# A change to a kernel

A Trainium2 kernel in raw Bass. Each change is traced through the code before it is run; then its result is given, and at the end why.

## The inputs

From the reference program:

~~~python
kernel_name = 'mk_early_fusion_d1_tok_img768_r4_0cab35'
~~~

The reference program's inputs, by name, type and shape:

~~~text
x: float32 [4, 3, 96, 96]
txt: float32 [4, 512, 192]
L0_tok_W: float32 [192, 768]
L0_tok_b: float32 [192]
L0_tok_class_token: float32 [1, 192]
L0_tok_pos_embedding: float32 [37, 192]
L0_attn_w_qkv: float32 [192, 576]
L0_attn_b_qkv: float32 [576]
L0_attn_w_out: float32 [192, 192]
L0_attn_b_out: float32 [192]
L0_attn_w_mem: float32 [192, 192]
L0_attn_b_mem: float32 [192]
L0_attn_memory: float32 [1, 64, 192]
L0_ffn_router_w: float32 [8, 192]
L0_ffn_w1: float32 [8, 192, 768]
L0_ffn_w2: float32 [8, 768, 192]
~~~

## The kernel

This version passes the check below. Parts that the changes do not touch are left out, as marked.

~~~python
from contextlib import ExitStack
import concourse.bass as bass
from concourse import mybir
from concourse.alu_op_type import AluOpType as ALU
F32 = mybir.dt.float32
BF16 = mybir.dt.bfloat16
U32 = mybir.dt.uint32
I32 = mybir.dt.int32
F32R = mybir.dt.float32r
ACT = mybir.ActivationFunctionType
AX = mybir.AxisListType.X
P = 128
B = 4
D = 192
DL = D - P
H, HD = 12, 16
NPATCH = 36
NIMG = NPATCH + 1
NTXT = 512
T = NIMG + NTXT
TT = 5
NT = B * TT
PD = 768
PC = PD // P
MEM = 64
GH = 4
G = H // GH
KQ = 6 * HD
KM = KQ + 4
KEYS = 5 * P
SIDE = 64
# ... lines 32 to 34 left out
VW = 32
NE, DFF, TOPK = 8, 768, 2
FC = DFF // P
SLOT_TILES = (B * T * TOPK + NE * (P - 1)) // P
EXP_TILES = (B * T + P - 1) // P
EPS = 1e-5
GUESS, NEWTON = float(0x5f3759df), 3
NROWS = B * T + P
HOTS = 10
STEP = 1.5 * P * 2.0 ** 23
# ... lines 45 to 51 stand in the diff
C_PREF = 3 * P
C_TAU = C_PREF + NE
C_K = C_TAU + SLOT_TILES
C_VALID = C_K + EXP_TILES
C_SEL = C_VALID + NT
C_ROW = C_SEL + NIMG
# ... lines 58 to 63 stand in the diff
CHUNKS = [(e, w) for e in range(NE) for w in WEIGHTS]
A_HIGH, A_LOW, B_BOTH, W2 = 0, DFF, 2 * DFF, 3 * DFF
EW = W2 + FC * 2 * D
EARLY = 11
# ... lines 68 to 84 stand in the diff
        return 0.34 * (2 if s[1] % TT == TT - 1 else 1)
    return SPAN.get(s[0])
def needs(s):
    kind, i = s[0], s[1]
    batch = G * NC * TT
    if kind == "ln1":
        return [("refined", 0 if i < TT else 1)]
# ... lines 92 to 106 stand in the diff
        return [("moments", NT - 1)]
    if kind == "max":
        return [("loaded", i)]
    if kind == "negmax":
        return [("max", i, TT - 1, 2)] + ([("maxT", i - 2)] if i >= 2 else [])
    if kind == "maxT":
# ... lines 113 to 125 left out
    if kind == "whi":
        return [("landed", i)]
    before = {"attT": "att", "proj": "attT", "ln2": "rstd", "ln2T": "ln2", "router": "ln2T"}
    if kind == "rstd":
        return [("proj", i * TT + TT - 1)]
    if kind == "ln2":
        return [("rstd", i // TT)]
    return [(before[kind], i)] if kind in before else []
class Clocks:
# ... lines 135 to 141 stand in the diff
    def ready(self, s):
        when = 0.0
        for k in needs(s):
            if k not in self.at:
                return None
            if not (s[0] == "score" and k[0] == "value"):
                when = max(when, self.at[k])
        return when
    def idle(self, s):
        when, i = self.ready(s), s[1]
# ... lines 152 to 158 stand in the diff
        return max(0.0, when - self.now["PE"]) + (MODE if (s[0] == "value") != self.columns else 0.0)
    def issue(self, s):
        kind, i, at, on = s[0], s[1], self.at, self.on
        when, end, done = self.ready(s), None, None
        if span(s) is not None:
            ring = kind not in ("score", "value")
            if ring:
                slot = self.jobs % R
                self.jobs += 1
                when = max(when, self.free[slot])
            end = on("PE", span(s) + (MODE if (kind == "value") != self.columns else 0.0), when) + LAG
            self.columns = kind == "value"
            at[s] = end
        if kind == "img":
            done = on("DVE", 0.4, end)
        elif kind == "moments":
            at[s] = on("DVE", 0.55)
        elif kind == "first":
            at[("refined", 1)] = on("DVE", 3.4)
        elif kind in ("ln1", "ln2"):
            at[s] = on("DVE", 0.4, when) + 0.05
            if kind == "ln2":
                on("SP", 1.4, at[s])
        elif kind in ("xT", "attT", "ln2T"):
# ... lines 183 to 195 stand in the diff
        elif kind == "load":
            at[s] = on("SP", 5.5, when)
            at[("loaded", i * G + s[2])] = at[s] + 2.3
        elif kind == "max":
            done = on("DVE", 0.61 if s[2] < TT - 1 or s[3] < 2 else 0.4, end) + 0.05
        elif kind == "negmax":
            at[s] = on("DVE", 0.66, when) + 0.08
        elif kind == "maxT":
            done = on("ACT", 1.25, end)
# ... lines 205 to 209 left out
        elif kind == "norm":
            done = on("DVE", 0.6, end)
            if s[2]:
                at[("att", i)] = on("DVE", 0.38) + 0.05
        elif kind == "proj":
            done = on("DVE", 0.36, end) + 0.05
            at[s] = on("DVE", 0.65)
        elif kind == "rstd":
            at[s] = on("DVE", 3.4, when)
        elif kind == "router":
            done = on("DVE", 0.2, end)
        elif kind == "whi":
            on("ACT", (0.81, 1.62, 1.15)[i % 3], when)
        elif kind == "wload":
            at[("landed", i)] = on("SP", 0.5, when) + 5.0
        if done is not None and span(s) is not None and kind not in ("score", "value"):
# ... lines 226 to 236 stand in the diff
        ([("attT", b * TT + t - 1)] if 1 <= t <= TT else []) +
        ([("proj", b * TT + t - 2)] if 2 <= t else []))]
    gate = lambda b: [("rstd", b)] + [s for t in range(TT + 2) for s in (
        ([("ln2", b * TT + t)] if t < TT else []) +
        ([("ln2T", b * TT + t - 1)] if 1 <= t <= TT else []) +
        ([("router", b * TT + t - 2)] if 2 <= t else []))]
    units, NG = TT * NC, B * G
    scores, values, images, maxes, rest, loads, weights = streams = [[] for _ in range(7)]
    def spread(stream, stages, start, end):
        cost = [WORK.get(s[0], 0.1) for s in stages]
        done = 0.0
# ... lines 248 to 264 left out
    maxes.sort(key=lambda z: z[0])
    for b in range(B):
        at = b * G * units
# ... lines 268 to 277 left out
    while any(h < len(x) for h, x in zip(head, streams)):
# ... lines 279 to 282 left out
        _, _, n, s = min(choice)
# ... lines 284 to 288 left out
    take = lambda n: [("whi", k) for _, k in zip(range(n), late)]
    for s in merge(B - 1) + gate(B - 1):
        order.append(s)
        tile = s[1] % TT
        if s[0] == "attT":
            order += take(1 if tile < TT - 1 else 4)
        elif s[0] == "ln2T" and tile != TT - 2:
            order += take(1 if tile < TT - 1 else 2)
# ... lines 297 to 307 stand in the diff
            drains.append((who, count[who]))
    return place, drains
PLACE, DRAINS = ring_plan()
def build(nc, a, out):
    ctx = ExitStack()
    sb = lambda name, shape, dt=F32: ctx.enter_context(nc.sbuf_tensor(name, shape, dt))
    sem = lambda name: ctx.enter_context(nc.semaphore(name))
    with ctx:
        cst = sb("cst", [P, C_N])
        ident, tri, ones = cst[:, C_ID:C_ID + P], cst[:, C_TRI:C_TRI + P], cst[:, C_ONE:C_ONE + P]
        identb = sb("identb", [P, P], BF16)
# ... lines 319 to 337 left out
        mv = sb("mv", [P, NT, 2])
# ... lines 339 to 343 left out
        xT = [sb("xT_a", [P, 2, P]), sb("xT_b", [DL + 1, 2, P])]
        logit = sb("logit", [P, NT, NE])
        koffb = sb("koffb", [KM - KQ, KEYS], BF16)
        with ExitStack() as first:
            fsb = lambda name, shape: first.enter_context(nc.sbuf_tensor(name, shape, F32))
# ... lines 349 to 352 left out
            wmem = [fsb("wmem_a", [P, D]), fsb("wmem_b", [DL + 1, D])]
            memT = [fsb("memT_a", [P, MEM]), fsb("memT_b", [DL + 1, MEM])]
            koff = fsb("koff", [KM - KQ, KEYS])
            wqkv = [fsb("wqkv_a", [P, 3 * D]), fsb("wqkv_b", [DL + 1, 3 * D])]
# ... lines 357 to 360 left out
        both = sb("both", [P, NT, NE])
# ... lines 362 to 366 left out
        keep = sb("keep", [P, NE, NT])
# ... lines 368 to 374 left out
        end = sb("end", [P, NE])
# ... lines 376 to 390 left out
        with ExitStack() as attention:
            asb = lambda name, shape, dt=F32: attention.enter_context(nc.sbuf_tensor(name, shape, dt))
            qst, kst, val = [], [], []
            for sl in range(2):
                qst.append(asb(f"qst{sl}", [P, H, T], BF16))
# ... lines 396 to 404 stand in the diff
            mt = asb("mt", [P, 2, TT, GH, 2])
            mp = asb("mp", [P, 2, TT, GH, 4], BF16)
            mrow = asb("mrow", [MROW + 8, T], BF16)
            pr = asb("pr", [P, PB, 2, 2 * QC])
            oT.append(asb("oT1", [P, G, 2, T]))
            rec = asb("rec", [P, 2, G, GH])
            prod = asb("prod", [P, 2, G, GH, HD])
            att = asb("att", [P, 2, D])
# ... lines 413 to 415 left out
        rings = ctx.enter_context(nc.psum_tensor("rings", [P, R, 512], F32))
        ring = [rings[:, i, :] for i in range(R)]
        swap = nc.dram_tensor("parts_transposed", (B, 2 * D, 3, KEYS), BF16, kind="Internal").ap()
        xrow = nc.dram_tensor("normalised", (NROWS, 2 * P), F32, kind="Internal").ap()
        ld_cst, ld_img, ld_first, ld_txt, ld_qkv, ld_mem, ld_out = (sem(n) for n in (
            "ld_cst", "ld_img", "ld_first_txt", "ld_txt", "ld_qkv", "ld_mem", "ld_out"))
        ld_w = [sem(f"ld_weights_up{e}") for e in range(NE)]
        ld_w2 = [sem(f"ld_weights_down{e}") for e in range(NE)]
        s_whi, s_wlo = sem("s_weights_high"), sem("s_weights_low")
        s_hst, s_xst = sem("s_residual_stored"), sem("s_normalised_stored")
        s_ring = sem("s_ring")
        s_dr = {"A": sem("s_drain_act"), "D": sem("s_drain_dve")}
# ... lines 428 to 436 stand in the diff
        s_neg = sem("s_neg")
        s_mrow = sem("s_mrow")
        s_moff = sem("s_moff")
        s_score, s_exp, s_value, s_keep = sem("s_score"), sem("s_exp"), sem("s_value"), sem("s_keep")
        s_att = sem("s_att")
        s_ln2 = sem("s_ln2")
        s_shift, s_p = sem("s_shift"), sem("s_p")
        s_hot = sem("s_hot")
        s_onehot = sem("s_onehot")
        s_list = sem("s_list")
        s_route, s_gates = sem("s_route"), sem("s_gates")
        s_half = sem("s_y_half")
        s_xh = sem("s_slot_xT_high")
        s_x = [sem("s_slot_x_even"), sem("s_slot_x_odd")]
        s_mx, s_mxT = sem("s_slot_xT_ps"), sem("s_slot_xT")
        s_h, s_g, s_hTp = sem("s_hidden"), sem("s_gelu"), sem("s_hiddenT_ps")
        s_hThi, s_hT = sem("s_hiddenT_high"), sem("s_hiddenT")
# ... lines 454 to 460 stand in the diff
            k = PLACE[key] - R
            if k >= 0:
                who, n = DRAINS[k]
                eng.wait_ge(s_dr[who], n)
        def job_done(eng, key):
            eng.wait_ge(s_ring, PLACE[key] + 1)
        def drained(eng, key):
            who, n = DRAINS[PLACE[key]]
            eng.wait_ge(s_dr[who], n)
        def expert_part(k):
            e, w = CHUNKS[k]
            blocks = wts[:, e, W2:EW].rearrange("p (x l d) -> p x l d", l=2, d=D)
# ... lines 473 to 480 stand in the diff
            sp.dma_start(cst[:], a["cst"]).then_inc(ld_cst, 16)
            def load(dst, src, done):
                sp.dma_start(dst[0][:], a[src][0:P, :]).then_inc(done, 16)
                sp.dma_start(dst[1][:], a[src][P:P + dst[1].shape[0], :]).then_inc(done, 16)
            def load_text(b, done):
                sp.dma_start(h_all[:, b * TT:b * TT + TT - 1, :],
                             a["txt"][b].rearrange("(t p) d -> p t d", p=P)).then_inc(done, 16)
            sp.dma_start(koff[:], a["koff"]).then_inc(ld_mem, 16)
            load(memT, "memT", ld_mem)
# ... lines 490 to 494 left out
            load(wout, "wout", ld_out)
            load(wr, "wr", ld_out)
            sp.wait_ge(ld_cst, 16)
            for dst, width, done in ((out, D, s_hst), (xrow, 2 * P, s_xst)):
                sp.dma_start(dst[B * T:NROWS, :], cst[:, 0:width]).then_inc(done, 16)
            sp.wait_ge(s_koff, 1)
            for sl in range(2):
                sp.dma_start(kst[sl][KQ:KM, :, :],
                             koffb[:].rearrange("p (o k) -> p o k", o=1).to_broadcast([KM - KQ, H, KEYS])).then_inc(s_koffst, 16)
# ... lines 504 to 510 stand in the diff
                    sp.wait_ge(s_swap, 16 * (b + 1))
                    if b >= 2:
                        sp.wait_ge(s_score, (b - 1) * G * NC * TT)
                    if b >= 1:
                        sp.wait_ge(s_load[j], 16 * 2 * 6 * b)
                    for dst, row0, cols, which in ((qst, 0, T, Q_PARTS), (kst, D, KEYS, K_PARTS)):
                        heads = slice(j * GH, (j + 1) * GH)
                        src = swap[b, row0:row0 + D].rearrange("(h d) s t -> d h s t", d=HD)
                        for k, part in enumerate(which):
                            sp.dma_start(dst[b % 2][k * HD:(k + 1) * HD, heads, :],
                                         src[:, heads, part, 0:cols]).then_inc(s_load[j], 16)
                elif s[0] == "maxT":
                    g = s[1]
                    sp.wait_ge(s_mrow, g + 1)
# ... lines 525 to 527 left out
                elif s[0] == "ln2":
                    i = s[1]
                    b, t = divmod(i, TT)
                    n = rows_of(t)
                    r = b * T + (NIMG + t * P if t < TT - 1 else 0)
                    sp.wait_ge(s_ln2, i + 1)
                    sp.dma_start(out[r:r + n, :], h_all[0:n, i, :]).then_inc(s_hst, 16)
                    sp.dma_start(xrow[r:r + n, 0:D], xn[0:n, i, :]).then_inc(s_xst, 16)
                    sp.dma_start(xrow[r:r + n, D:2 * P], xn[0:n, i, P:D]).then_inc(s_xst, 16)
                elif s[0] == "wload":
                    k = s[1]
# ... lines 539 to 545 stand in the diff
                    elif k == EARLY:
                        sp.wait_ge(s_value, B * G * NC * TT)
                    elif k == 3 * (NE - 2) + 2:
                        job_done(sp, ("attT", NT - 1, 0))
                    raw = expert_part(k)
                    if w == "w1b":
                        for dst in raw:
                            sp.dma_start(dst.bitcast(F32), a["w1"][P:D, e * DFF:(e + 1) * DFF]).then_inc(ld_w[e], 16)
                    elif w == "w1a":
                        sp.dma_start(raw[1].bitcast(F32), a["w1"][0:P, e * DFF:(e + 1) * DFF]).then_inc(ld_w[e], 16)
                    else:
                        sp.dma_start(raw[1].bitcast(F32), a["w2"][:, e * FC * D:(e + 1) * FC * D].rearrange(
                            "p (x d) -> p x d", d=D)).then_inc(ld_w2[e], 16)
        @block.gpsimd
        def _(pool):
# ... lines 561 to 567 stand in the diff
                pool.wait_ge(s_const, k + 1)
            steps = [0]
            def link(ins):
                steps[0] += 1
                ins.then_inc(s_pchain, 1)
                pool.wait_ge(s_pchain, steps[0])
            def low_part(k):
                e, w = CHUNKS[k]
                high, low = expert_part(k)
                pool.wait_ge(s_whi, k + 1)
                if w == "w1b":
                    high = stage[DL:P, e % 2, 0:DFF]
                for x in range(3):
                    part = slice(x * DFF // 3, (x + 1) * DFF // 3) if w != "w2" else slice(x * FC // 3, (x + 1) * FC // 3)
                    at_part = (slice(None), part) if w != "w2" else (slice(None), part, slice(None))
# ... lines 583 to 602 stand in the diff
            def gather(i):
                pool.indirect_dma_start(
                    out=mx_in[:, i % 2, :], out_offset=None, in_=xrow,
                    in_offset=bass.IndirectOffsetOnAxis(ap=row[:, i:i + 1], axis=0)).then_inc(s_x[i % 2], 16)
# ... lines 607 to 627 left out
        def _(act):
            def transposed(dst, key, buf, n):
                job_done(act, key)
                act.activation(dst[0][:, buf, 0:n], bank(key)[:, 0:n], ACT.Copy)
                act.activation(dst[1][0:DL, buf, 0:n], bank(key)[0:DL, P:P + n], ACT.Copy).then_inc(s_dr["A"], 1)
            act.dma_start(tokw[:], a["tokw"]).then_inc(ld_img, 16)
            act.dma_start(patchT[:], a["patchT"]).then_inc(ld_img, 16)
            act.dma_start(clsb[:], a["clsb"]).then_inc(ld_img, 16)
# ... lines 636 to 673 stand in the diff
                    job_done(act, s + (0,))
                    if b >= 2:
# ... lines 676 to 686 stand in the diff
                    if g >= 1:
                        act.wait_ge(s_moff, 16 * GH * g)
                    for r in (0, MROW):
                        ins = act.activation(mrow[r:r + 8, :], bank(s + (0,))[:].bitcast(BF16)[r:r + 8, 0:T], ACT.Copy)
                    ins.then_inc(s_dr["A"], 1)
                    act.wait_ge(s_dr["A"], DRAINS[PLACE[s + (0,)]][1])
                    act.sem_inc(s_mrow, 1)
# ... lines 694 to 699 left out
                elif kind == "keep":
# ... lines 701 to 706 left out
                    act.activation(oT[b % 2][:, g % G, :, q * QC:(q + 1) * QC],
                                   psO[:, 0:2 * QC].rearrange("p (l q) -> p l q", l=2), ACT.Copy).then_inc(s_keep, 1)
# ... lines 709 to 712 left out
                elif kind == "whi":
                    k = s[1]
                    e, w = CHUNKS[k]
                    high, low = expert_part(k)
# ... lines 717 to 720 left out
                    if w == "w1b":
# ... lines 722 to 724 left out
                        act.activation(high, high.bitcast(F32), ACT.Copy).then_inc(s_whi, 1)
                    else:
                        act.activation(high, low.bitcast(F32), ACT.Copy).then_inc(s_whi, 1)
# ... lines 728 to 731 left out
            def high(i, cur):
                act.wait_ge(s_hTp, i + 1)
                act.wait_ge(s_y, i - 1) if not isinstance(i, int) or i >= 2 else None
                for half in range(2):
                    act.activation(hTh[:, cur, half * W:(half + 1) * W], ring[1 + half][:, 0:W], ACT.Copy).then_inc(s_hThi, 1)
            def result(i, cur):
                act.wait_ge(s_ysum, i + 1)
                act.wait_ge(s_acc, 16 * i - 16) if not isinstance(i, int) or i >= 2 else None
                act.activation(yb[:, cur, :], ysum[:, cur, :], ACT.Copy, scale=gate_of[:, bass.ds(i, 1)]).then_inc(s_ysb, 1)
# ... lines 741 to 758 left out
        def _(pe):
            def group(dst, pairs, **kw):
                for n, (l, r) in enumerate(pairs):
                    ins = pe.matmul(dst, l, r, start=(n == 0), stop=(n == len(pairs) - 1), **kw)
                return ins
            def transpose2(dst, src, n):
                pe.transpose(dst[:, 0:n], src[:, 0:P], ident[0:n, 0:n])
                return pe.transpose(dst[0:DL, P:P + n], src[:, P:D], ident[0:n, 0:n])
            pe.wait_ge(ld_cst, 16)
            def image(b):
                key = ("img", b, 0)
                job_free(pe, key)
# ... lines 771 to 794 stand in the diff
                kind = s[0]
                if JOBS.get(kind):
                    i = s[1]
                    b, t = divmod(i, TT)
                    n = rows_of(t)
                if kind == "img":
                    image(s[1])
                elif kind == "xT":
# ... lines 803 to 818 stand in the diff
                    if t == 0 and j == 0:
                        pe.wait_ge(s_load[g % G], 16 * 2 * 6 * (g // G + 1))
                    job_free(pe, s + (0,))
                    if t < TT - 1 and j < GH:
                        products = [(j, 0, 0, 0, NTXT)]
                    elif t < TT - 1:
                        products = [(x, 0, x * P, NTXT, KEYS) for x in range(GH)]
# ... lines 826 to 833 left out
                    ins.then_inc(s_ring, 1)
                elif kind == "maxT":
# ... lines 836 to 845 left out
                    ins.then_inc(s_ring, 1)
# ... lines 847 to 883 left out
                elif kind == "norm":
# ... lines 885 to 891 left out
                    ins.then_inc(s_ring, 1)
                elif kind == "attT":
                    pe.wait_ge(s_att, i + 1)
                    job_free(pe, s + (0,))
                    transpose2(bank(s + (0,)), att[0:n, i % 2, :], n).then_inc(s_ring, 1)
                elif kind == "proj":
                    drained(pe, ("attT", i, 0))
                    job_free(pe, s + (0,))
                    group(bank(s + (0,))[0:n, 0:D], [(xT[k][:, i % 2, 0:n], wout[k][:]) for k in range(2)]).then_inc(s_ring, 1)
                elif kind == "ln2T":
                    pe.wait_ge(s_ln2, i + 1)
                    job_free(pe, s + (0,))
                    transpose2(bank(s + (0,)), xn[0:n, i, :], n).then_inc(s_ring, 1)
                elif kind == "router":
                    drained(pe, ("ln2T", i, 0))
                    job_free(pe, s + (0,))
                    group(bank(s + (0,))[0:n, 0:NE],
                          [(xT[0][:, i % 2, 0:n], wr[0][:]), (xT[1][0:DL, i % 2, 0:n], wr[1][:])]).then_inc(s_ring, 1)
            pe.wait_ge(s_hot, 1)
            for c, (m, counted) in enumerate(((tri, both[:]), (ones, both[:].rearrange("p i e -> p e i")))):
                job_free(pe, ("rank", c))
                dst = bank(("rank", c))[:, 0:NT * NE].rearrange("p (x y) -> p x y", y=(NE, NT)[c])
                pe.matmul(dst, m, counted, start=True, stop=True).then_inc(s_ring, 1)
            pe.wait_ge(s_keep, B * G * NC)
# ... lines 916 to 938 left out
            def up(i, cur, e):
                pe.wait_ge(s_mxT, i + 1)
                part = lambda off: wts[:, bass.ds(e, 1), off:off + W].rearrange("p o n -> p (o n)")
# ... lines 942 to 964 left out
            for c in range(2):
                drained(pe, ("rank", c))
# ... lines 967 to 987 left out
        def _(dve):
            steps = [0]
            def link(ins):
                steps[0] += 1
                ins.then_inc(s_chain, 1)
                dve.wait_ge(s_chain, steps[0])
# ... lines 994 to 1002 left out
            def normalise(i):
                n = rows_of(i % TT)
                return dve.tensor_scalar(xn[0:n, i, :], h_all[0:n, i, :], mv[0:n, i, 0:1], rstd[0:n, i:i + 1],
                                         ALU.subtract, ALU.mult)
            def moments(i):
                n = rows_of(i % TT)
# ... lines 1009 to 1021 stand in the diff
            def image(b):
                job_done(dve, ("img", b, 0))
                dve.tensor_tensor(h_all[0:NIMG, b * TT + TT - 1, :], bank(("img", b, 0))[0:NIMG, 0:D], pos[:],
                                  ALU.add).then_inc(s_dr["D"], 1)
                drained(dve, ("img", b, 0))
# ... lines 1027 to 1035 stand in the diff
                moments(t)
            dve.wait_ge(ld_img, 64)
            image(0)
            moments(TT - 1)
            variances(0, TT)
            refine(0, TT)
            dve.wait_ge(ld_txt, 16 * (B - 1))
            for s in ORDER:
# ... lines 1044 to 1047 left out
                b, t = divmod(i, TT)
                n = rows_of(t)
                if kind == "img":
                    image(i)
                elif kind == "moments":
                    moments(i)
                elif kind == "first":
                    variances(TT, NT)
# ... lines 1056 to 1068 stand in the diff
                    n = rows_of(t)
                    job_done(dve, s + (0,))
                    if t == TT - 1:
                        rows2 = bank(s + (0,))[0:SIDE + n]
                        if j < 2:
                            ins = dve.tensor_reduce(mx[0:SIDE + n, g % 2, t, j:j + 1], rows2, AX, ALU.max)
                        else:
                            ins = dve.tensor_reduce(mt[0:SIDE + n, g % 2, t, 0:2],
# ... lines 1077 to 1081 left out
                    ins.then_inc(s_dr["D"], 1)
                elif kind == "negmax":
                    g = s[1]
                    u = g % 2
                    drained(dve, ("max", g, TT - 1, 2, 0))
                    if g >= 2:
                        dve.wait_ge(s_ring, PLACE[("maxT", g - 2, 0)] + 1)
# ... lines 1089 to 1092 left out
                    dve.scalar_tensor_tensor(out=parts[:, :, :, 1], in0=m, scalar=-1.0, in1=parts[:, :, :, 0],
                                             op0=ALU.mult, op1=ALU.subtract).then_inc(s_neg, 1)
                elif kind == "norm":
                    u, l = i % 2, s[2]
                    job_done(dve, s + (0,))
                    src = bank(s + (0,))[0:n, 0:G * P].rearrange("p (g j w) -> p g j w", g=G, w=VW)
                    link(dve.reciprocal(rec[0:n, l], src[:, :, :, HD]))
                    r = rec[0:n, l].rearrange("p g (j o) -> p g j o", o=1).to_broadcast([n, G, GH, HD])
                    dve.tensor_tensor(prod[0:n, l], src[:, :, :, 0:HD], r, ALU.mult).then_inc(s_dr["D"], 1)
                    if l == 0:
                        continue
                    if i >= 2:
                        dve.wait_ge(s_ring, PLACE[("attT", i - 2, 0)] + 1)
                    drained(dve, s + (0,))
# ... lines 1107 to 1109 left out
                elif kind == "proj":
                    job_done(dve, s + (0,))
                    dve.tensor_tensor(h_all[0:n, i, :], bank(s + (0,))[0:n, 0:D], h_all[0:n, i, :], ALU.add).then_inc(s_dr["D"], 1)
                    drained(dve, s + (0,))
# ... lines 1114 to 1120 left out
                elif kind == "router":
                    job_done(dve, s + (0,))
                    dve.tensor_copy(logit[0:n, i, :], bank(s + (0,))[0:n, 0:NE]).then_inc(s_dr["D"], 1)
            drained(dve, ("router", NT - 1, 0))
# ... lines 1125 to 1142 left out
            dve.tensor_tensor(w8[:], logit[:], wide(m12[:, 0, :]), ALU.subtract).then_inc(s_shift, 1)
            dve.tensor_tensor(dd[:], m12[:, 1, :], m12[:, 0, :], ALU.subtract).then_inc(s_shift, 1)
            dve.memset(one8[:], 1.0).then_inc(s_chain, 1)
            steps[0] += 1
            link(dve.memset(keep[:], 1.0))
            dve.memset(keep[:, :, 0:1], 0.0).then_inc(s_chain, 1)
            dve.tensor_copy(colb[:], cst[:, C_COL:C_COL + P]).then_inc(s_chain, 1)
            dve.tensor_copy(taub[:], cst[:, C_TAU:C_TAU + SLOT_TILES]).then_inc(s_chain, 1)
# ... lines 1151 to 1154 left out
            rank = bank(("rank", 0))[:, 0:NT * NE].rearrange("p (i e) -> p i e", e=NE)
# ... lines 1156 to 1158 left out
            count = upto[:, :, NT - 1:NT].to_broadcast([P, NE, EXP_TILES])
# ... lines 1160 to 1173 left out
            for q in range(2 * NT // HOTS):
# ... lines 1175 to 1178 left out
                dve.tensor_tensor(hot[:, cols], along(colb, P), column(within, P), ALU.is_equal).then_inc(s_chain, 1)
# ... lines 1180 to 1205 left out
            dve.tensor_copy(tex[:], texf[:]).then_inc(s_dr["D"], 2)
# ... lines 1207 to 1217 left out
            dve.sem_inc(s_gates, 1)
            def slot_T(i, cur):
# ... lines 1220 to 1223 left out
                dve.tensor_tensor(xl[:, cur, :], ring[0][:, 0:2 * P], xh[:, cur, :], ALU.subtract).then_inc(s_mxT, 1)
            def low(i, cur):
                for half in range(2):
                    cols = slice(half * W, (half + 1) * W)
                    dve.wait_ge(s_hThi, 2 * i + 1 + half)
                    dve.tensor_tensor(hTl[:, cur, cols], ring[1 + half][:, 0:W], hTh[:, cur, cols],
                                      ALU.subtract).then_inc(s_hT, 1)
# ... lines 1231 to 1251 left out
def kernel(x, txt, L0_tok_W, L0_tok_b, L0_tok_class_token, L0_tok_pos_embedding, L0_attn_w_qkv, L0_attn_b_qkv,
# ... lines 1253 to 1287 left out
    mem = f(L0_attn_memory)[0]
# ... lines 1289 to 1305 left out
    ins, aps = {}, {}
# ... lines 1307 to 1314 left out
~~~

## The check

Each version is built for the chip and then run in the instruction-level simulator with its race detector on. The run must end, and the outputs must be finite and agree with the reference within bounds. A version can fail by a data race, a semaphore race, a deadlock, NaN or inf, wrong values, a read of memory that it has not written, or a refusal by the build. The simulator fills memory that was never written with NaN and refuses most reads of bytes that still belong to an earlier tile.

## Change 1, to the kernel above

~~~diff
--- before.py
+++ after.py
@@ -45,7 +45,10 @@
 SW = 1152
 Q_PARTS, K_PARTS = (0, 0, 0, 1, 1, 2), (0, 1, 2, 0, 1, 0)
 QKC = 2 * D // P
-CHUNKS_OF = ((0, 2), (2, 3))
+PAD = KEYS - MEM
+HALF = PAD // 2
+JQ = 2 * QKC
+RB = 3
 R = 3
 PB = 4
 C_ID, C_TRI, C_ONE = 0, P, 2 * P
@@ -58,6 +61,8 @@
 C_EMPTY = C_ROW + 2 * NT
 C_COL = C_EMPTY + 1
 C_N = C_COL + P
+def split_on_dve(n):
+    return n < JQ and n % 2 == 0
 def rows_of(t):
     return P if t < TT - 1 else NIMG
 WEIGHTS = ("w1a", "w1b", "w2")
@@ -68,17 +73,15 @@
 EARLY_DFF = 3 * 3
 LEAD = 16
 PHASE = 0.42
-WORK = {"xT": 0.3, "qk": 1.3, "v": 0.7, "split": 0.75, "stack": 0.5, "max": 0.8, "norm": 0.8, "attT": 0.3, "proj": 1.4,
+WORK = {"xT": 0.3, "qk": 1.1, "v": 0.7, "rest": 0.3, "split": 0.5, "max": 0.8, "norm": 0.8, "attT": 0.3, "proj": 1.4,
         "rstd": 2.0, "ln2": 0.3, "ln2T": 0.3, "router": 0.4, "whi": 2.0, "wload": 0.5}
 LAG = 0.21
 MODE = 0.11
-SPAN = {"img": 2.3, "xT": 0.25, "qk": 1.46, "v": 0.74, "maxT": 0.46, "norm": 0.34, "attT": 0.25, "proj": 0.70, "ln2T": 0.25,
+SPAN = {"img": 2.3, "xT": 0.25, "qk": 1.09, "v": 0.74, "maxT": 0.46, "norm": 0.34, "attT": 0.25, "proj": 0.70, "ln2T": 0.25,
         "router": 0.34, "score": 0.325}
 PULL = 0.1
 AHEAD = 24.0
 def span(s):
-    if s[0] == "stack":
-        return (0.40, 0.22)[s[2]]
     if s[0] == "max":
         return ((0.22 if s[3] < GH else 0.24) if s[2] < TT - 1 else (0.33 if s[3] < 2 else 0.30))
     if s[0] == "value":
@@ -92,15 +95,16 @@
     if kind == "xT":
         return [("ln1", i)]
     if kind == "qk":
-        return [("xT", i)] + ([("split", i - 2, 0)] if i >= 2 else [])
+        b, x = divmod(i, JQ)
+        return [("xT", b * TT + (2 if x < QKC else TT - 1))] + ([("swapped", b - 1)] if b and not x else [])
+    if kind == "rest":
+        return [("high", i)] + ([("split", i - RB)] if i >= RB else [])
     if kind == "v":
         return [("xT", i)] + ([("value", (i // TT - 1) * batch - 1)] if i >= 2 * TT else [])
     if kind == "split":
-        return [("split", i, 0)] if s[2] else [("qk", i)] + ([("turned", i - 2, 1)] if i >= 2 else [])
-    if kind == "stack":
-        return [("split", i, 1)] + ([("swapped", i // TT - 1)] if i % TT == 0 and i else [])
+        return [("rest", i)]
     if kind == "swap":
-        return [("stack", i * TT + TT - 1, 1)]
+        return [("split", i * JQ + JQ - 2), ("split", i * JQ + JQ - 1)]
     if kind == "load":
         return [("swapped", i)] + ([("score", (i - 1) * batch - 1)] if i >= 2 else [])
     if kind == "first":
@@ -135,7 +139,7 @@
     def __init__(self):
         self.now = dict.fromkeys(("PE", "DVE", "ACT", "POOL", "SP"), 0.0)
         self.free, self.jobs, self.columns = [0.0] * R, 0, False
-        self.at = {("refined", 0): 0.0}
+        self.at, self.bank_of = {("refined", 0): 0.0}, {}
     def on(self, engine, cost, ready=0.0):
         self.now[engine] = max(self.now[engine], ready) + cost
         return self.now[engine]
@@ -152,7 +156,7 @@
         if when is None:
             return None
         if span(s) is None:
-            engine = "POOL" if s[0] == "split" and i >= TT else {"keep": "ACT", "whi": "ACT", "swap": "SP", "load": "SP", "wload": "SP"}.get(s[0], "DVE")
+            engine = "POOL" if s[0] == "split" and not split_on_dve(i) else {"keep": "ACT", "whi": "ACT", "swap": "SP", "load": "SP", "wload": "SP"}.get(s[0], "DVE")
             return max(0.0, when - max(self.now[engine], self.now["PE"]))
         if s[0] not in ("score", "value"):
             when = max(when, self.free[self.jobs % R])
@@ -183,13 +187,16 @@
             at[("turned", i)] = end
             done = on("ACT", 0.45, end)
             at[s] = done + 0.1
-        elif kind in ("qk", "v"):
-            done = at[s] = on("ACT", 0.49 if kind == "qk" else 0.38, end)
+        elif kind == "qk":
+            at[("high", i)] = on("ACT", 0.42, end) + 0.08
+            self.bank_of[i], done = slot, 1e9
+        elif kind == "v":
+            done = at[s] = on("ACT", 0.38, end)
+        elif kind == "rest":
+            at[s] = on("DVE", 0.45, when) + 0.08
+            self.free[self.bank_of[i]] = at[s]
         elif kind == "split":
-            at[s] = (on("DVE", 0.95, when) if i < TT else on("POOL", 1.8, when)) + 0.08
-        elif kind == "stack":
-            at[("turned", i, s[2])] = end
-            done = at[s] = on("ACT", (0.82, 0.5)[s[2]], max(end, when))
+            at[s] = (on("DVE", 0.75, when) if split_on_dve(i) else on("POOL", 1.4, when)) + 0.08
         elif kind == "swap":
             at[s] = on("SP", 0.4, when)
             at[("swapped", i)] = at[s] + 5.0
@@ -226,11 +233,12 @@
             self.free[slot] = done
         at.setdefault(s, when)
 def plan():
-    front = lambda b: [("ln1", b * TT), ("ln1", b * TT + 1), ("xT", b * TT)] + [s for t in range(TT + 1) for s in (
-        ([("ln1", b * TT + t + 2)] if t + 2 < TT else []) +
-        ([("xT", b * TT + t + 1)] if t + 1 < TT else []) +
-        ([("qk", b * TT + t), ("v", b * TT + t)] + [("split", b * TT + t, x) for x in range(2)] if t < TT else []) +
-        ([("stack", b * TT + t - 1, x) for x in range(2)] if 1 <= t else []))] + [("swap", b)]
+    def front(b):
+        t, n = b * TT, b * JQ
+        return [("ln1", t), ("ln1", t + 1), ("xT", t), ("ln1", t + 2), ("xT", t + 1), ("ln1", t + 3), ("xT", t + 2), ("ln1", t + 4),
+                ("qk", n), ("xT", t + 3), ("rest", n), ("split", n), ("qk", n + 1), ("xT", t + 4),
+                ("rest", n + 1), ("split", n + 1)] + [s for x in range(2, JQ) for s in (
+                    ("qk", n + x), ("v", t + x - 2), ("rest", n + x), ("split", n + x))] + [("swap", b), ("v", t + TT - 1)]
     maxima = lambda g: [("max", g, t, j) for t in range(TT) for j in range(GH + 1 if t < TT - 1 else 3)] + [("negmax", g)]
     merge = lambda b: [s for t in range(TT + 2) for s in (
         ([("norm", b * TT + t, l) for l in range(2)] if t < TT else []) +
@@ -297,11 +305,11 @@
     order += [("gates",)]
     return order
 ORDER = plan()
-JOBS = {"img": "D", "mem": "AA", "memT": "AA", "xT": "A", "qk": "A", "v": "A", "stack": "A", "max": "D",
+JOBS = {"img": "D", "mem": "DA", "xT": "A", "qk": "D", "v": "A", "max": "D",
         "maxT": "A", "norm": "D", "attT": "A", "proj": "D", "ln2T": "A", "router": "D", "rank": "DD"}
 def ring_plan():
     place, drains, count = {}, [], {"A": 0, "D": 0}
-    for s in [("mem",), ("img", 0), ("memT",)] + ORDER + [("rank",)]:
+    for s in [("mem",), ("img", 0)] + ORDER + [("rank",)]:
         for part, who in enumerate(JOBS.get(s[0], "")):
             count[who] += 1
             place[s + (part,)] = len(drains)
@@ -396,9 +404,8 @@
                 kst.append(asb(f"kst{sl}", [P, H, KEYS], BF16))
                 val.append(asb(f"val{sl}", [P, 6, H, VW]))
                 if sl == 0:
-                    qk = asb("qk", [P, 2, 2 * D])
-                    qkp = asb("qk_parts", [P, 2, 3, 2 * D], BF16)
-                    rest = asb("rest", [P, 2 * D])
+                    rest = asb("rest", [P, RB, HALF])
+                    xTf = [asb("xT_front_a", [P, PAD]), asb("xT_front_b", [DL + 1, PAD])]
                     partsT = asb("partsT", [P, QKC, 3, KEYS], BF16)
                     oT = [asb("oT0", [P, G, 2, T])]
             mx = asb("mx", [P, 2, TT, GH])
@@ -428,9 +435,10 @@
         s_chain = sem("s_chain")
         s_const = sem("s_const")
         s_xn = sem("s_xn")
-        s_split, s_split_pool = sem("s_split"), sem("s_split_pool")
+        s_high, s_split, s_split_pool = sem("s_high"), sem("s_split"), sem("s_split_pool")
+        s_rest = sem("s_rest")
         s_pchain = sem("s_pchain")
-        s_memsplit = sem("s_memsplit")
+        s_memhigh, s_memsplit = sem("s_memhigh"), sem("s_memsplit")
         s_koff, s_koffst = sem("s_koff"), sem("s_koff_placed")
         s_swap = sem("s_swap_stored")
         s_load = [sem(f"s_stacked_group{j}") for j in range(G)]
@@ -454,7 +462,7 @@
         s_y, s_ysum, s_ysb = sem("s_y"), sem("s_y_sum"), sem("s_y_sbuf")
         s_acc = sem("s_accumulated")
         W = DFF // 2
-        N_CONST = 14
+        N_CONST = 16
         def bank(key):
             return ring[PLACE[key] % R]
         def job_free(eng, key):
@@ -473,8 +481,11 @@
             return {"w1a": (wts[:, e, A_HIGH:A_HIGH + DFF], wts[:, e, A_LOW:A_LOW + DFF]),
                     "w1b": (wts[0:DL, e, B_BOTH:W2], wts[DL:P, e, B_BOTH:W2]),
                     "w2": (blocks[:, :, 0, :], blocks[:, :, 1, :])}[w]
-        def split_done(eng, i, step):
-            eng.wait_ge(*((s_split, 2 * i + step + 1) if i < TT else (s_split_pool, 2 * (i - TT) + step + 1)))
+        def split_done(eng, n):
+            eng.wait_ge(*((s_split, n // 2 + 1) if split_on_dve(n) else (s_split_pool, n // 2 + 1 if n < JQ else n - JQ // 2 + 1)))
+        def part(n, k):
+            half, c = divmod(n % JQ, QKC)
+            return partsT[:, c, k, half * HALF:(half + 1) * HALF]
         block = ctx.enter_context(nc.Block())
         @block.sync
         def _(sp):
@@ -504,7 +515,11 @@
             for s in ORDER:
                 if s[0] == "swap":
                     b = s[1]
-                    drained(sp, ("stack", b * TT + TT - 1, 1, 0))
+                    sp.wait_ge(s_high, (b + 1) * JQ)
+                    for x in range(JQ - 2, JQ):
+                        split_done(sp, b * JQ + x)
+                    if b == 0:
+                        sp.wait_ge(s_memsplit, 1)
                     sp.dma_start(swap[b].rearrange("(c p) s t -> p c s t", p=P), partsT[:]).then_inc(s_swap, 16)
                 elif s[0] == "load":
                     _, b, j = s
@@ -539,7 +554,7 @@
                     e, w = CHUNKS[k]
                     if k == 0:
                         sp.wait_ge(s_value, (B - 1) * G * NC * TT)
-                        split_done(sp, NT - 1, 1)
+                        split_done(sp, B * JQ - 1)
                         sp.wait_ge(s_swap, 16 * B)
                     elif k == EARLY_DFF:
                         sp.wait_ge(s_att, (B - 1) * TT)
@@ -561,7 +576,8 @@
             fills = [f for v in val for f in (
                 (v[:], 0.0), (v[:, 0:TT - 1, :, HD:HD + 1], 1.0),
                 (v[0:NIMG, TT - 1:TT, :, HD:HD + 1], 1.0), (v[MEM:P, TT:TT + 1, :, HD:HD + 1], 1.0))] + [
-                     (xT[1][DL:DL + 1, :, :], 1.0), (qk[0:MEM, 0, 0:D], 0.0), (mv[:], 1.0), (mx[:], 0.0),
+                     (xT[1][DL:DL + 1, :, :], 1.0), (xTf[1][DL:DL + 1, :], 1.0), (partsT[:, 0, :, PAD:KEYS], 0.0),
+                     (partsT[0:SIDE, 1, :, PAD:KEYS], 0.0), (mv[:], 1.0), (mx[:], 0.0),
                      (mt[:], 0.0), (logit[:], 0.0)]
             for k, (dst, v) in enumerate(fills):
                 pool.memset(dst, v).then_inc(s_const, 1)
@@ -583,20 +599,12 @@
                     ins = pool.tensor_tensor(low[at_part], low[at_part].bitcast(F32), high[at_part], ALU.subtract)
                 ins.then_inc(s_wlo, 1)
                 pool.wait_ge(s_wlo, k + 1)
-            split_done(pool, TT - 1, 1)
             for s in ORDER:
-                if s[0] == "split" and s[1] >= TT:
-                    _, i, step = s
-                    n = rows_of(i % TT)
-                    high, middle, low = (qkp[0:n, i % 2, part, :] for part in range(3))
-                    if step == 0:
-                        drained(pool, ("qk", i, 0))
-                        job_done(pool, ("stack", i - 2, 1, 0))
-                        link(pool.tensor_copy(high, qk[0:n, i % 2, :]))
-                        link(pool.tensor_tensor(rest[0:n, :], qk[0:n, i % 2, :], high, ALU.subtract))
-                    else:
-                        link(pool.tensor_copy(middle, rest[0:n, :]))
-                        link(pool.tensor_tensor(low, rest[0:n, :], middle, ALU.subtract))
+                if s[0] == "split" and not split_on_dve(s[1]):
+                    n = s[1]
+                    pool.wait_ge(s_rest, n + 1)
+                    link(pool.tensor_copy(part(n, 1), rest[:, n % RB, :]))
+                    link(pool.tensor_tensor(part(n, 2), rest[:, n % RB, :], part(n, 1), ALU.subtract))
                     pool.sem_inc(s_split_pool, 1)
                 elif s[0] == "whi":
                     low_part(s[1])
@@ -636,38 +644,32 @@
             act.dma_start(pos[:], a["pos"]).then_inc(ld_img, 16)
             act.wait_ge(s_const, N_CONST)
             job_done(act, ("mem", 0))
-            act.activation(qk[0:MEM, 0, D:2 * D], bank(("mem", 0))[0:MEM, 0:D], ACT.Copy).then_inc(s_dr["A"], 1)
+            act.activation(partsT[SIDE:P, 1, 0, PAD:KEYS], bank(("mem", 0))[SIDE:P, 0:MEM], ACT.Copy)
+            act.activation(partsT[:, 2, 0, PAD:KEYS], bank(("mem", 0))[:, MEM:2 * MEM], ACT.Copy).then_inc(s_memhigh, 1)
             job_done(act, ("mem", 1))
             for sl in range(2):
                 ins = act.activation(val[sl][MEM:P, TT, :, 0:HD],
                                      bank(("mem", 1))[MEM:P, 0:D].rearrange("p (h d) -> p h d", h=H), ACT.Copy)
             ins.then_inc(s_dr["A"], 1)
             act.activation(koffb[:], koff[:], ACT.Copy).then_inc(s_koff, 1)
-            def transposed_parts(key, x, n, col):
-                c0, c1 = CHUNKS_OF[x]
-                job_done(act, key)
-                src = bank(key)[:].bitcast(BF16)[:, 0:(c1 - c0) * 3 * P].rearrange("p (x t) -> p x t", t=P)
-                dst = partsT[:, c0:c1].rearrange("p c s t -> p (c s) t")
-                ins = act.activation(dst[:, :, col:col + n], src[:, :, 0:n], ACT.Copy)
-                if n == NIMG:
-                    ins = act.activation(dst[:, :, T:KEYS - MEM], src[:, :, 0:KEYS - MEM - T], ACT.Copy)
-                ins.then_inc(s_dr["A"], 1)
-            for x in range(2):
-                transposed_parts(("memT", x), x, MEM, KEYS - MEM)
             for s in ORDER:
                 kind = s[0]
-                if kind in ("xT", "attT", "ln2T"):
+                if kind == "xT":
+                    t, key = s[1] % TT, s + (0,)
+                    job_done(act, key)
+                    for src, dst, n in ((0, t * P, rows_of(t)),) + (((0, T, PAD - T),) if t == TT - 1 else ()):
+                        act.activation(xTf[0][:, dst:dst + n], bank(key)[:, src:src + n], ACT.Copy)
+                        ins = act.activation(xTf[1][0:DL, dst:dst + n], bank(key)[0:DL, P + src:P + src + n], ACT.Copy)
+                    ins.then_inc(s_dr["A"], 1)
+                elif kind in ("attT", "ln2T"):
                     i = s[1]
                     transposed(xT, s + (0,), i % 2, rows_of(i % TT))
                 elif kind == "qk":
-                    i = s[1]
-                    n = rows_of(i % TT)
+                    n = s[1]
                     job_done(act, s + (0,))
-                    if i >= 2:
-                        split_done(act, i - 2, 0)
-                    else:
-                        act.wait_ge(s_memsplit, 1)
-                    act.activation(qk[0:n, i % 2, :], bank(s + (0,))[0:n, 0:2 * D], ACT.Copy).then_inc(s_dr["A"], 1)
+                    if n % JQ == 0 and n:
+                        act.wait_ge(s_swap, 16 * (n // JQ))
+                    act.activation(part(n, 0), bank(s + (0,))[:, 0:HALF], ACT.Copy).then_inc(s_high, 1)
                 elif kind == "v":
                     b, t = divmod(s[1], TT)
                     n = rows_of(t)
@@ -676,11 +678,6 @@
                         act.wait_ge(s_value, (b - 1) * G * NC * TT)
                     act.activation(val[b % 2][0:n, t, :, 0:HD],
                                    bank(s + (0,))[0:n, 0:D].rearrange("p (h d) -> p h d", h=H), ACT.Copy).then_inc(s_dr["A"], 1)
-                elif kind == "stack":
-                    b, t = divmod(s[1], TT)
-                    if b >= 1 and t == 0 and s[2] == 0:
-                        act.wait_ge(s_swap, 16 * b)
-                    transposed_parts(s + (0,), s[2], rows_of(t), t * P)
                 elif kind == "maxT":
                     g = s[1]
                     job_done(act, s + (0,))
@@ -771,24 +768,13 @@
                 group(bank(key)[0:NIMG, 0:D], [(cst[0:2, C_SEL:C_SEL + NIMG], clsb[:])] +
                       [(patchT[:, k, b, :], tokw[:, k, :]) for k in range(PC)]).then_inc(s_ring, 1)
             pe.wait_ge(ld_mem, 80)
-            for c, rows in enumerate((slice(0, MEM), slice(MEM, P))):
-                key = ("mem", c)
-                job_free(pe, key)
-                group(bank(key)[rows, 0:D], [(memT[k][:], wmem[k][:]) for k in range(2)]).then_inc(s_ring, 1)
+            job_free(pe, ("mem", 0))
+            group(bank(("mem", 0))[SIDE:P, 0:MEM], [(wmem[k][:, 0:SIDE], memT[k][:]) for k in range(2)])
+            group(bank(("mem", 0))[:, MEM:2 * MEM], [(wmem[k][:, SIDE:D], memT[k][:]) for k in range(2)]).then_inc(s_ring, 1)
+            job_free(pe, ("mem", 1))
+            group(bank(("mem", 1))[MEM:P, 0:D], [(memT[k][:], wmem[k][:]) for k in range(2)]).then_inc(s_ring, 1)
             pe.wait_ge(ld_img, 64)
             image(0)
-            pe.wait_ge(s_memsplit, 1)
-            def transpose_parts(key, x, buf, n):
-                c0, c1 = CHUNKS_OF[x]
-                job_free(pe, key)
-                for c in range(c0, c1):
-                    for part in range(3):
-                        at_col = ((c - c0) * 3 + part) * P
-                        ins = pe.transpose(bank(key)[:].bitcast(BF16)[:, at_col:at_col + n],
-                                           qkp[0:n, buf, part, c * P:(c + 1) * P], identb[0:n, 0:n])
-                ins.then_inc(s_ring, 1)
-            for x in range(2):
-                transpose_parts(("memT", x), x, 0, MEM)
             pe.wait_ge(ld_qkv, 32)
             pe.wait_ge(ld_out, 64)
             for s in ORDER:
@@ -803,16 +789,18 @@
                     pe.wait_ge(s_xn, i + 1)
                     job_free(pe, s + (0,))
                     transpose2(bank(s + (0,)), xn[0:n, i, :], n).then_inc(s_ring, 1)
-                elif kind in ("qk", "v"):
+                elif kind == "qk":
+                    b, x = divmod(i, JQ)
+                    half, c = divmod(x, QKC)
+                    drained(pe, ("xT", b * TT + (2 if half == 0 else TT - 1), 0))
+                    job_free(pe, s + (0,))
+                    group(bank(s + (0,))[:, 0:HALF], [(wqkv[k][:, c * P:(c + 1) * P], xTf[k][:, half * HALF:(half + 1) * HALF])
+                                                     for k in range(2)]).then_inc(s_ring, 1)
+                elif kind == "v":
                     drained(pe, ("xT", i, 0))
-                    lhs = (xT[0][:, i % 2, 0:n], xT[1][:, i % 2, 0:n])
-                    c0, c1 = (0, 2 * D) if kind == "qk" else (2 * D, 3 * D)
                     job_free(pe, s + (0,))
-                    group(bank(s + (0,))[0:n, 0:c1 - c0],
-                          [(lhs[k], wqkv[k][:, c0:c1]) for k in range(2)]).then_inc(s_ring, 1)
-                elif kind == "stack":
-                    split_done(pe, i, 1)
-                    transpose_parts(s + (0,), s[2], i % 2, n)
+                    group(bank(s + (0,))[0:n, 0:D], [(xTf[k][:, t * P:t * P + n], wqkv[k][:, 2 * D:3 * D])
+                                                    for k in range(2)]).then_inc(s_ring, 1)
                 elif kind == "max":
                     _, g, t, j = s
                     n, sl = rows_of(t), g // G % 2
@@ -1009,13 +997,9 @@
                 link(dve.bn_stats(stats[0:n, i, :], h_all[0:n, i, :]))
                 dve.bn_aggr(mv[0:n, i, :], stats[0:n, i, :]).then_inc(s_chain, 1)
                 steps[0] += 1
-            def split(step, n, buf):
-                high, middle, low = (qkp[0:n, buf, part, :] for part in range(3))
-                if step == 0:
-                    link(dve.tensor_copy(high, qk[0:n, buf, :]))
-                    return dve.tensor_tensor(rest[0:n, :], qk[0:n, buf, :], high, ALU.subtract)
-                link(dve.tensor_copy(middle, rest[0:n, :]))
-                return dve.tensor_tensor(low, rest[0:n, :], middle, ALU.subtract)
+            def middle_low(n):
+                link(dve.tensor_copy(part(n, 1), rest[:, n % RB, :]))
+                link(dve.tensor_tensor(part(n, 2), rest[:, n % RB, :], part(n, 1), ALU.subtract))
             dve.wait_ge(ld_cst, 16)
             link(dve.tensor_copy(identb[:], ident))
             dve.wait_ge(s_const, N_CONST)
@@ -1027,9 +1011,17 @@
             def variances(n0, n1):
                 dve.wait_ge(s_chain, steps[0])
                 link(dve.tensor_scalar(ve[:, n0:n1], mv[:, n0:n1, 1], EPS, None, ALU.add))
+            dve.wait_ge(s_memhigh, 1)
+            pieces = [(slice(SIDE, P), 1, 0), (slice(0, P), 2, MEM)]
+            for k, (rows, c, col) in enumerate(pieces):
+                ins = dve.tensor_tensor(rest[rows, k, 0:MEM], bank(("mem", 0))[rows, col:col + MEM], partsT[rows, c, 0, PAD:KEYS], ALU.subtract)
+                ins.then_inc((s_chain, s_dr["D"])[k], 1)
+            steps[0] += 1
+            dve.wait_ge(s_chain, steps[0])
             drained(dve, ("mem", 0))
-            for step in range(2):
-                link(split(step, MEM, 0))
+            for k, (rows, c, col) in enumerate(pieces):
+                link(dve.tensor_copy(partsT[rows, c, 1, PAD:KEYS], rest[rows, k, 0:MEM]))
+                link(dve.tensor_tensor(partsT[rows, c, 2, PAD:KEYS], rest[rows, k, 0:MEM], partsT[rows, c, 1, PAD:KEYS], ALU.subtract))
             dve.sem_inc(s_memsplit, 1)
             dve.wait_ge(ld_first, 16)
             for t in range(TT - 1):
@@ -1056,13 +1048,17 @@
                     refine(TT, NT)
                 elif kind == "ln1":
                     normalise(i).then_inc(s_xn, 1)
+                elif kind == "rest":
+                    dve.wait_ge(s_high, i + 1)
+                    if i >= RB:
+                        split_done(dve, i - RB)
+                    dve.tensor_tensor(rest[:, i % RB, :], bank(("qk", i, 0))[:, 0:HALF], part(i, 0), ALU.subtract).then_inc(s_dr["D"], 1)
+                    drained(dve, ("qk", i, 0))
+                    dve.sem_inc(s_rest, 1)
                 elif kind == "split":
-                    if i >= TT:
+                    if not split_on_dve(i):
                         continue
-                    if s[2] == 0:
-                        drained(dve, ("qk", i, 0))
-                        job_done(dve, ("stack", i - 2, 1, 0) if i >= 2 else ("memT", 1))
-                    link(split(s[2], n, i % 2))
+                    middle_low(i)
                     dve.sem_inc(s_split, 1)
                 elif kind == "max":
                     _, g, t, j = s
~~~

### Trace

1. The hunks in order.
- Constants: `CHUNKS_OF` goes. `PAD`=576, `HALF`=288, `JQ`=6 and `RB`=3 arrive, with `split_on_dve`.
- Planner: new costs; `needs` for qk, rest, split and swap; `Clocks.bank_of` holds a slot at 1e9 until `rest`; new `front`.
- `JOBS`: mem "DA", qk "D"; memT and stack are gone.
- SBUF: `qk` and `qkp` go; `rest` is [P,3,288]; `xTf` arrives.
- Semaphores `s_high`, `s_rest`, `s_memhigh`; `N_CONST` 16; `split_done` and `part`.
- SP: swap waits and the first wload wait.
- Pool: two fills for `partsT`, one for `xTf`, and the new split.
- ACT: memory copies into `partsT`, xT into `xTf`, qk high part.
- PE: the `("mem", 0)` products arrive transposed; qk has weights stationary; v reads `xTf`.
- DVE: `middle_low`, memory pieces, `rest`.

2. Fill count. `val` gives 2×4=8. Then xT, xTf, partsT twice, mv, mx, mt and logit make 8 more: 16. `N_CONST = 16` agrees.

3. Feature layout. Chunk 0 is q 0..127. Chunk 1 is q 128..191 on partitions 0..63 and k 0..63 on 64..127. Chunk 2 is k 64..191. Memory product `wmem[k][:, 0:SIDE]` lands on partitions 64..127, columns 0..63; `wmem[k][:, SIDE:D]` fills 128 partitions, columns 64..127. ACT copies them into chunks 1 and 2, columns 576..639. The q rows of those columns are the two zero fills. Every byte of columns 576..639 thus has a writer for all three parts: part 0 by ACT, 1 and 2 by DVE, q by Pool.

4. Does the second memory group's start damage the first? Both share a bank and the upper quadrants. The Trainium skill's PSUM page says the start flag clears bits, not data. The first group has already stopped and nothing accumulates on it later, so its sums stand.

5. Operand legality. Output at partition 64 with M=64 is a legal column tile. qk output is 288 fp32 = 1152 bytes, inside one 2 KiB bank. Contractions are 128 and 65 rows on both operands. The DVE subtraction takes one PSUM and one SBUF input. The memory pieces start at partition 64 on all operands, or at 0 on all. Pool's new split touches only `rest` and `partsT`, both SBUF.

6. xTf contents. Tiles 0..3 write columns 0..511 and tile 4 writes 512..548. The extra copy takes source 0..26 to columns 549..575; 27 ≤ 37, so the source is written. Row 64 is the ones fill, which ACT waits for through `N_CONST` and PE inherits through `drained(xT)`. Half 0 needs columns 0..287, tiles 0..2, and waits xT tile 2. Half 1 waits tile 4. v waits its own tile.

7. Is single-buffered `xTf` overwritten early? ACT writes batch b+1 after `job_done(act, key)` of a transpose that stands after `("v", t + TT - 1)` of batch b in the front list. Matmuls complete in program order by the skill's TensorE page, so the count implies the old readers have finished.

8. Ring counts. mem0 is DRAINS[0]=(D,1), mem1 (A,1), img0 (D,2). DVE increments "D" once in the k=1 piece, then in `image(0)`: 1, 2. ACT's first "A" increment is the memory value copy. PE issues mem0, mem1, img0. The removed memT jobs have neither producer nor waiter left. qk increments "D" only in `rest`, and ACT's qk copy increments `s_high` instead.

9. Bank conflict inside a qk bank: ACT reads first and DVE waits `s_high` i+1 before reading. The next PE user waits the "D" drain. For memory bank 0, `s_memhigh` follows ACT's second copy. These accesses are serial.

10. split counts. DVE does n=0,2,4, giving `s_split` 1,2,3. Pool does 1,3,5, giving 1,2,3, then n=6: 6-3+1=4, and n=23: 21. Three plus eighteen is 21. Slots of `rest`: i=3 waits split 0 (`s_split`≥1), i=4 waits split 1 (pool≥1), i=7 waits split 4 (`s_split`≥3), i=23 waits split 20 (pool≥18). `s_rest` is raised after `drained`, so Pool reads landed bytes. The memory use of `rest` ends in linked DVE waits before i=0.

11. partsT reuse. ACT at n=6 waits `s_swap` 16, at n=18 waits 48. Middle and low writes follow through `s_high` and `s_rest`. SP before swap b waits `s_high` 6(b+1) and the last two splits: for b=0, n=4 on `s_split` 3 and n=5 on pool 3. Both streams are covered. Memory pieces are covered by `s_memsplit`.

12. Space: removed 3072+4608+1536=9216 bytes; added 3456+4608=8064. It shrinks by 1152, so `partsT`, `oT0` and everything after start lower. Does a weight load now overlap live data? Where `wts` lies is left out. If it shares the attention base, sl0 is 13176+15360+9216=37752, the temporaries end at 45816, partsT at 57336, oT0 at 70512. Chunks 0..8 end at 3×18432=55296, below 57336. Chunks 9 and 10 end at 64512, below 70512, after the `s_att` wait. Chunk 11 reaches 73728 but waits on every value.

13. `xTf` then lies under expert 2 (36864..55296). Its last reader is v of batch 3 tile 4, placed after the swap, so the `s_swap` and split waits do not cover it. `sp.wait_ge(s_value, (B - 1) * G * NC * TT)` does, if that v precedes the last value of batch 2 in PE order. It sits next to swap 3 in its stream, and batch 3's loads need about 5+5.5 µs of modelled time after the swap, so front(3) should be planned well inside batch 2. The spreading lines are left out; the suspicion is small but not closed by a printed line.

14. Can the ring deadlock? qk n holds a bank until DVE runs `rest`. If three DVE-drained jobs were ordered between them, PE would wait for `rest` n while DVE waited on the third job. `done = 1e9` makes every ring job on that slot look idle for 1e9, so the planner avoids it while any other stage is eligible. Inside the front only one ring job (xT or v) stands between qk and rest. If two max jobs enter first, xT or v may take the held slot harmlessly, since ACT drains it and DVE reaches `rest`. A third max would hang. The selection line is left out, but the reservation was written for exactly this case.

15. Remaining waits. ACT's wait on swap b-1 stands after that swap in the stream, and the planner requires `("swapped", b - 1)`. Pool waits only on `s_rest`, and `s_rest` waits on Pool three jobs back, so no cycle forms there.

16. Weighing. Layout, counts, fills and reuse all close. Two residual risks remain, both resting on the hidden planner: a bank held by qk while max jobs queue (a hang), and the weight load over `xTf` (a race). The riskiest new access is PE's late v read of `xTf`, covered by the `s_value` wait in SP. The forecast is a pass, with a hang as the likeliest miss.

Verdict before the run: it passes the check (chance of passing: 72 in 100).

### Result

The version failed with a data race.

~~~text
PsumBankConflict: PSUM bank conflict (core 0): PE WRITE(rings) and the earlier DVE READ(rings) both use PSUM bank 7, partitions 0-31, and nothing orders them: the earlier instruction is DVE instruction #141 and engine PE is only synchronized with DVE instructions through #140.
Prior Instruction I-6940 : DVE TensorTensor wait:S[s_split_pool]>=2 out=[dt.float32@rest_set:[[864, 128], [1, 288]]] in=[dt.float32@rings_set+1024:[[1536, 128], [1, 288]], dt.bfloat16@partsT_set:[[5760, 128], [1, 288]]] op=AluOpType.subtract  update:S[s_drain_dve]++1
Current Instruction I-2514 :  PE Matmult wait:S[s_drain_dve]>=51 out=[dt.float32@rings_set+1024:[[1536, 128], [1, 288]]] in=[dt.float32@xT_front_a_set:[[576, 128], [1, 288]], dt.float32@wqkv_a_set+128:[[576, 128], [1, 128]]] start_tensor_calc=True stop_tensor_calc=False tile_size=(128, 128) tile_position=(0, 0) 
~~~

## Trying a fix

The PE matmul reads `wqkv_a_set+128` and the start of `xT_front_a`, so it is chunk 1, half 0. DVE #141, waiting `s_split_pool` for 2 (split 3), is `rest` 6, reading ring slot 2; the matmul is likely qk 7, three jobs after qk 6. `ring_plan` counts a drain at the job's place in `ORDER`, but with `"qk": "D"` the increment comes at the later `rest`. A max likely stands between them: DVE drains it first, its increment makes 51, and `rest` 6 makes 52. PE's wait for 51 lets it overwrite the bank being read. `drained(dve, ("qk", i, 0))` trusts the same number, so `s_rest` may rise early. The qk drain must be counted at `rest`; doing so in `ring_plan` mends every reader of `DRAINS`.

~~~diff
--- before.py
+++ after.py
@@ -312,7 +312,13 @@
     for s in [("mem",), ("img", 0)] + ORDER + [("rank",)]:
         for part, who in enumerate(JOBS.get(s[0], "")):
+            place[s + (part,)] = len(drains)
+            if s[0] == "qk":
+                drains.append(None)
+                continue
             count[who] += 1
-            place[s + (part,)] = len(drains)
             drains.append((who, count[who]))
+        if s[0] == "rest":
+            count["D"] += 1
+            drains[place[("qk", s[1], 0)]] = ("D", count["D"])
     return place, drains
 PLACE, DRAINS = ring_plan()
~~~

Each DVE drain now carries the number that DVE's own order gives it, so a reuse of a qk bank waits for its `rest`, and max jobs in between get their true, smaller counts. The total is unchanged, and every qk has one `rest`. The new risk is a hang: a max on the held slot ordered before `rest` would now block, where the wrong count let it through. The 1e9 reservation should prevent that, so a pass is likelier. Chance of passing: 80 in 100.

The patched version passed the check.

The pass confirms that numbering the qk drain at `rest` orders the reuse of the bank, and that no hang arose in that run; the patched version was not run on a chip. That a max stood between the two, and that the matmul was qk 7, stay guesses about left-out planner lines. The patch cures the fault and gives up no printed part of the change. Freedom from a hang still rests on the planner's 1e9 reservation.

## Why change 1 failed

The deciding rule is from the code: on a semaphore that one engine raises, a wait for a count covers an instruction of that engine only if that instruction's increment, or a later one of the engine, must be among those that reach the count. Here one engine makes them all in order, so the number awaited must be no smaller than the place of that increment in DVE's order. Before the change ACT drained each qk at the qk stage itself, so both orders agreed.

A chip could be harmed too: the early write can destroy a product still being read, and the Trainium skill's PSUM page says a TensorE write meeting a VectorE read in one bank and quadrant raises `PSUM_COLLISION`.

The trace in hindsight. Step 9 went wrong: "The next PE user waits the "D" drain... These accesses are serial." It took the number in `DRAINS` for the increment made by `rest`. Step 8 compared only mem0, mem1 and img0, where both orders agree. Setting `count[who] += 1` at qk beside the increment at `rest`, with one `max` between, shows the swap.

Step 14 put max jobs exactly there but asked only about a hang. With the misnumbered counter, the first max's drain satisfies the wait for qk's slot, so a third max would race instead of hang. For the same reason xT or v could not take the held slot "harmlessly". In the patched version the hang is the danger to ask about, and the run showed none.

Step 10's "`s_rest` is raised after `drained`, so Pool reads landed bytes" is false for the failing version: that `drained` can pass on an earlier max's increment, and `sem_inc` can then precede the subtraction's completion.

Step 13's worry about the weight load was left to the run, and the patched version's run reported no such race.

Step 16's "Layout, counts, fills and reuse all close" is false for the counts and for the reuse of the PSUM slots, and its "Two residual risks remain" left out the one that struck. As to waits on other engines, Step 15's "Pool waits only on `s_rest`" holds for the split alone: in the same walk of `ORDER`, `low_part` also waits on `s_whi`.

To carry over. When a change moves a job's drain to another stage of the order and counts it on a semaphore that other jobs share, compare the order in which the plan assigns numbers with the order in which the engine makes the increments, with another job of that engine placed between.
